# A change to a kernel

A Trainium2 kernel in raw Bass. Each change is traced through the code before it is run; then its result is given, and at the end why.

## The inputs

From the reference program:

~~~python
kernel_name = 'mk_prb_d1_jaxref_r4_2f3741'
_drawn_inputs = setup_inputs
def setup_inputs(seed: int=0):
    np.random.seed(seed)
    _w = jnp.asarray
    def _L0_attn_setup():
        import jax, jax.numpy as jnp
        import numpy as np
        B, N, C, H = (8, 1024, 256, 16)
        D = C // H
        EPS = 1e-12
        def _l2norm(x):
            n = jnp.sqrt(jnp.sum(x * x, axis=-1, keepdims=True))
            return x / jnp.maximum(n, EPS)
        key = jax.random.key(seed)
        ks = jax.random.split(key, 5)
        return {'x': jax.random.normal(ks[0], (B, N, C), dtype=jnp.float32), 'qkv_w': jax.random.normal(ks[1], (C, 3 * C), dtype=jnp.float32) * 0.02, 'qkv_b': jax.random.normal(ks[2], (3 * C,), dtype=jnp.float32) * 0.02, 'proj_w': jax.random.normal(ks[3], (C, C), dtype=jnp.float32) * 0.02, 'proj_b': jax.random.normal(ks[4], (C,), dtype=jnp.float32) * 0.02}
    _L0_attn_in = _L0_attn_setup()
    def _L0_ffn_setup():
        import jax, jax.numpy as jnp
        import numpy as np
        HIDDEN = 256
        INTER = 1024
        key = jax.random.key(seed)
        k1, k2, k3, k4, k5 = jax.random.split(key, 5)
        hidden_states = jax.random.normal(k1, (4, 512, HIDDEN), dtype=jnp.float32)
        W1 = jax.random.normal(k2, (HIDDEN, INTER), dtype=jnp.float32) * (1.0 / np.sqrt(HIDDEN))
        b1 = jax.random.normal(k3, (INTER,), dtype=jnp.float32) * 0.02
        W2 = jax.random.normal(k4, (INTER, HIDDEN), dtype=jnp.float32) * (1.0 / np.sqrt(INTER))
        b2 = jax.random.normal(k5, (HIDDEN,), dtype=jnp.float32) * 0.02
        return {'hidden_states': hidden_states, 'W1': W1, 'b1': b1, 'W2': W2, 'b2': b2}
    _L0_ffn_in = _L0_ffn_setup()
    _d = {'L0_attn_x': _L0_attn_in['x'], 'L0_attn_qkv_w': _L0_attn_in['qkv_w'], 'L0_attn_qkv_b': _L0_attn_in['qkv_b'], 'L0_attn_proj_w': _L0_attn_in['proj_w'], 'L0_attn_proj_b': _L0_attn_in['proj_b'], 'L0_ffn_W1': _L0_ffn_in['W1'], 'L0_ffn_b1': _L0_ffn_in['b1'], 'L0_ffn_W2': _L0_ffn_in['W2'], 'L0_ffn_b2': _L0_ffn_in['b2']}
    _x0 = _d['L0_attn_x']
    _d['L0_attn_x'] = jax.random.normal(jax.random.fold_in(jax.random.key(seed), 1), (8, 1024, 256), dtype=_x0.dtype)
    del _x0
    return _d
def setup_inputs(seed=0):
    import zlib
    import numpy as np
    out = dict(_drawn_inputs(seed))
    spreads = {}
    factors = {'L0_attn_proj_b': 6.418, 'L0_ffn_b1': 8.0, 'L0_ffn_b2': 6.418}
    for name, (base, spread) in spreads.items():
        noise = np.random.default_rng([zlib.crc32(name.encode()), seed]).standard_normal(out[name].shape)
        drawn = base * np.exp(spread * noise) if base else spread * noise
        out[name] = jnp.asarray(drawn.astype(out[name].dtype))
    for name, factor in factors.items():
        out[name] = (out[name] * factor).astype(out[name].dtype)
    return out
~~~

## The kernel

This version passes the check below. Parts that the changes do not touch are left out, as marked.

~~~python
from contextlib import ExitStack
import numpy as np
import concourse.bass as bass
import concourse.mybir as mybir
F32, F32R = mybir.dt.float32, mybir.dt.float32r
ACT = mybir.ActivationFunctionType
ALU = mybir.AluOpType
AXIS = mybir.AxisListType
P = 128
BATCHES, TOKENS, C = 8, 1024, 256
HEADS = 16
D = C // HEADS
INTER = 1024
HALF = TOKENS // 2
TILES = HALF // P
PAIR = 2
PAIRS = TILES // PAIR
KC = C // P
JC = INTER // P
LN_EPS = 1e-5
# ... lines 21 to 27 stand in the diff
MOVES = GROUPS * GROUPS
def build(nc, x, qkv_w, qkv_b, proj_w, proj_b, w1, b1, w2, b2, out):
    x_halves = x.rearrange("b (u p t) c -> (b u) p (t c)", u=2, p=P)
    out_halves = out.rearrange("b (u p t) c -> (b u) p (t c)", u=2, p=P)
    ctx = ExitStack()
    with ctx:
        def sb(name, shape, dtype=F32):
            return ctx.enter_context(nc.sbuf_tensor(name, shape, dtype))
        def bank(name):
            return ctx.enter_context(nc.psum_tensor(name, [P, 512], F32))
        def sem(name):
            return ctx.enter_context(nc.semaphore(name))
        w1_hi, w1_lo = (sb(f"w1_{n}", [P, KC, INTER], F32R) for n in ("hi", "lo"))
        w2_hi, w2_lo = (sb(f"w2_{n}", [P, JC, C], F32R) for n in ("hi", "lo"))
        wqk_hi, wqk_lo = (sb(f"wqk_{n}", [P, KC, 2 * C], F32R) for n in ("hi", "lo"))
# ... lines 43 to 52 stand in the diff
        xn = sb("xn", [P, TILES, C])
        xn_hi, xn_lo = (sb(f"xn_{n}", [P, 2, TILES, C], F32R) for n in ("hi", "lo"))
        blocks = sb("blocks", [P, 2, GROUPS, KC, PAIRS, BLOCK, PAIR])
        x_blocks, q_blocks = blocks[:, 0], blocks[:, 1]
        xT_hi, xT_lo = (sb(f"xT_{n}", [P, 2, KC, HALF], F32R) for n in ("hi", "lo"))
# ... lines 58 to 60 left out
        qk_sq = sb("qk_sq", [P, 2, 2 * C])
# ... lines 62 to 66 left out
        kv_hi, kv_lo = (sb(f"kv_{n}", [P, KC, P], F32R) for n in ("hi", "lo"))
        m_hi, m_lo = (sb(f"m_{n}", [P, KC, C], F32R) for n in ("hi", "lo"))
        ln_parts = sb("ln_parts", [P, TILES, 6])
# ... lines 70 to 82 stand in the diff
        wv_raw, proj_raw = wvp_raw[:, 0], wvp_raw[:, 1]
        w_bank = [bank(f"w_bank{k}") for k in range(2)]
        v_bank = [bank(f"v_bank{k}") for k in range(2)]
        o_bank = [bank(f"o_bank{k}") for k in range(2)]
# ... lines 87 to 93 stand in the diff
        y_loaded = [sem(f"y_loaded{u}") for u in range(2)]
# ... lines 95 to 115 stand in the diff
        xT_hi_done, xT_lo_done = sem("xT_hi_done"), sem("xT_lo_done")
        qk_ready, qk_copied, qk_sq_done, qk_ss_done = (sem(f"qk_{n}") for n in ("ready", "copied", "sq_done", "ss_done"))
        qk_v_done, qk_sd_done, qk_y0_done, qk_e1_done, qk_e2_done, qk_rn_done = (
            sem(f"qk_{n}_done") for n in ("v", "sd", "y0", "e1", "e2", "rn"))
        k_done, q_done = sem("k_done"), sem("q_done")
        k_hi_done, k_lo_done = sem("k_hi_done"), sem("k_lo_done")
        g_done = sem("g_done")
        q_transposed, q_moved = sem("q_transposed"), sem("q_moved")
        qT_hi_done, qT_lo_done = sem("qT_hi_done"), sem("qT_lo_done")
        h_ready, h_done, h_lo_done = (sem(n) for n in ("h_ready", "h_done", "h_lo_done"))
# ... lines 126 to 132 left out
        def wait(eng, semaphore, count):
            if not (isinstance(count, int) and count <= 0):
                eng.wait_ge(semaphore, count)
# ... lines 136 to 139 left out
        def by_tile(columns):
            return columns.rearrange("f (a p b) -> f a b p", a=PAIRS, b=PAIR)
        def in_pairs(columns):
            return columns.rearrange("f (a b p) -> f a b p", a=PAIRS, b=PAIR)
        def part_columns(part):
            return (slice(None), slice(None), slice(part * 2 * P, (part + 1) * 2 * P))
# ... lines 146 to 158 left out
                end(b, b == BATCHES - 1)
        block = ctx.enter_context(nc.Block())
        @block.sync
# ... lines 162 to 177 stand in the diff
                sp.dma_start(x_sb[:, u, :, :].rearrange("p t c -> p (t c)"), x_halves[s]).then_inc(x_loaded[u], 16)
            def load_y(b, u):
                if isinstance(b, int) and b == 0:
                    sp.wait_ge(w1_ready, PARTS)
                wait(sp, stored[u], 16 * b)
# ... lines 183 to 192 left out
            def move_q(s, u):
                wait(sp, q_transposed, s + 1)
                move(q_blocks, qT_lo[:, u].bitcast(F32), q_moved)
# ... lines 196 to 206 stand in the diff
                sp.wait_ge(xn_split_done, 2)
                sp.wait_ge(xT_ready, 2 * KC)
                move_x(2)
# ... lines 210 to 234 left out
        def _(pool):
            def split_xn(s, u):
                wait(pool, g_done, s - 1)
                wait(pool, xn_hi_done, s + 1)
                nc.gpsimd.tensor_tensor(xn_lo[:, u], xn_of(s), xn_hi[:, u].bitcast(F32),
                                        ALU.subtract).then_inc(xn_split_done, 1)
            def add_bias(b, u):
                wait(pool, y_loaded[u], 16 * (b + 1))
# ... lines 243 to 283 stand in the diff
                pool.wait_ge(bias_o_loaded, 32)
                nc.gpsimd.tensor_tensor(bias_out[:], bias_out[:], bias_ffn, ALU.add).then_inc(bias_out_ready, 1)
                pool.wait_ge(wvp_loaded, 32)
                nc.gpsimd.tensor_copy(proj_hi[:], proj_raw).then_inc(wvp_hi_ready, 1)
                pool.wait_ge(wvp_hi_ready, 1)
                nc.gpsimd.tensor_tensor(proj_lo[:], proj_raw, proj_hi[:].bitcast(F32),
                                        ALU.subtract).then_inc(wvp_ready, 1)
# ... lines 291 to 306 left out
        def _(act):
            def copy(to, what):
                return nc.scalar.activation(to, what, ACT.Copy)
            def ln_sqrt(s):
# ... lines 311 to 317 stand in the diff
                elif not (isinstance(s, int) and s == 1):
                    wait(act, x_transposed, s - 2)
                    wait(act, xn_split_done, s)
                to = xn_of(s)
# ... lines 322 to 336 stand in the diff
                    copy(xT_hi[:, u, k, :], xT_raw[:, k, :]).then_inc(xT_hi_done, 1)
            def qk_out(s, t):
                wait(act, qk_ready, TILES * s + t + 1)
                wait(act, qk_ss_done, TILES * s + t - 1)
                nc.scalar.activation(qk_sq[:, t % 2, :], v_bank[t % 2][:], ACT.Square).then_inc(qk_sq_done, 1)
                if t == 0:
                    wait(act, q_transposed, s)
                    wait(act, k_lo_done, s)
                copy(qk[:, t, :], v_bank[t % 2][:]).then_inc(qk_copied, 1)
            def qk_sqrt(s):
                wait(act, qk_v_done, s + 1)
                nc.scalar.activation(qk_sd[:], qk_v[:], ACT.Sqrt).then_inc(qk_sd_done, 1)
# ... lines 349 to 352 left out
            def h_high(s, j):
                wait(act, h_ready, JC * s + j + 1)
                nc.scalar.activation(h_hi[:, j % RING, :], w_bank[j % 2][:], ACT.Relu).then_inc(h_done, 1)
            def qT_high(s, u):
                wait(act, q_moved, 16 * MOVES * (s + 1))
                for k in range(KC):
                    half = (slice(None), u, k)
                    copy(qT_hi[half], qT_lo[half].bitcast(F32)).then_inc(qT_hi_done, 1)
# ... lines 361 to 363 left out
            def m_high(b):
                wait(act, m_ready, b + 1)
                copy(m_hi[:], g_bank[:].rearrange("p (k n) -> p k n", k=KC)).then_inc(m_hi_done, 1)
            def w1_high(part):
                cols = part_columns(part)
                act.wait_ge(w1_raised, part + 1)
                copy(w1_hi[cols], w1_raw[cols]).then_inc(w1_hi_ready, 1)
            def w2_high(part):
# ... lines 372 to 428 stand in the diff
                h_high(s, 4)
                if not last:
                    ln_sqrt(s + 2)
# ... lines 432 to 434 left out
                if not last:
                    xn_high(s + 2, u)
                h_high(s, 5)
# ... lines 438 to 445 stand in the diff
                    qk_out(s + 1, 3)
                    h_high(s + 1, 0)
                    qk_sqrt(s + 1)
                if u == 1:
# ... lines 450 to 455 stand in the diff
                pass
            all_batches(act, opening, half, end)
        @block.vector
        def _(dve):
            def less(to, whole, high):
                return nc.vector.tensor_tensor(to, whole, high.bitcast(F32), ALU.subtract)
            def rsqrt(s, v, sd, y0, e, to, sd_done, y0_done, e1_done, e2_done, to_done):
                wait(dve, sd_done, s + 1)
                nc.vector.reciprocal(y0, sd).then_inc(y0_done, 1)
                wait(dve, y0_done, s + 1)
                nc.vector.tensor_tensor(e, v, y0, ALU.mult).then_inc(e1_done, 1)
                wait(dve, e1_done, s + 1)
                nc.vector.scalar_tensor_tensor(e, e, -0.5, y0, ALU.mult, ALU.mult).then_inc(e2_done, 1)
                wait(dve, e2_done, s + 1)
                nc.vector.scalar_tensor_tensor(to, e, 1.5, y0, ALU.add, ALU.mult).then_inc(to_done, 1)
                wait(dve, to_done, s + 1)
            def variance(s, b, u):
                first = is_first(s)
# ... lines 474 to 477 left out
                for t in range(TILES):
                    if first and t == TILES // 2:
                        wait(dve, x_loaded[0], 16)
                    done = nc.vector.bn_stats(ln_parts[:, t, :], x_sb[:, u, t, :])
# ... lines 482 to 490 left out
                nc.vector.scalar_tensor_tensor(ln_dif[:], ln_dif[:], 0.25, ln_dif[:], ALU.mult,
                                               ALU.mult).then_inc(ln_terms_done, 1)
                wait(dve, ln_terms_done, s + 1)
                nc.vector.tensor_tensor(ln_v[:], ln_m2[:], ln_dif[:], ALU.add).then_inc(ln_v_done, 1)
                wait(dve, ln_v_done, s + 1)
            def spread(s):
                wait(dve, xn_done, s)
# ... lines 498 to 518 stand in the diff
                less(w1_lo[cols], w1_raw[cols], w1_hi[cols]).then_inc(w1_ready, 1)
            def transpose_blocks(to, token_major, done):
                for a in range(PAIRS):
                    pair = token_major[:, a * PAIR:(a + 1) * PAIR, :].rearrange("p b (k j c) -> p b k j c", k=KC, c=BLOCK)
                    last = nc.vector.transpose(to[:, :, :, a].rearrange("p j k c b -> p b k j c"), pair)
                last.then_inc(done, 1)
            def transpose_x(s):
                wait(dve, xn_done, s + 1)
                wait(dve, x_moved, 16 * MOVES * (s - 2))
                transpose_blocks(x_blocks, xn[:], x_transposed)
            def transpose_q(s):
# ... lines 530 to 540 stand in the diff
                    less(xT_lo[:, u, k, :], xT_raw[:, k, :], xT_hi[:, u, k, :]).then_inc(xT_lo_done, 1)
            def sum_squares(s, t):
                wait(dve, qk_sq_done, TILES * s + t + 1)
                nc.vector.tensor_reduce(qk_v[:, t, :], qk_sq[:, t % 2, :].rearrange("p (h d) -> p h d", d=D),
                                        AXIS.X, ALU.add).then_inc(qk_ss_done, 1)
# ... lines 546 to 548 left out
            def norms(s):
                wait(dve, qk_v_done, s + 1)
                rsqrt(s, qk_v[:], qk_sd[:], qk_y0[:], qk_e[:], qk_rn[:],
                      qk_sd_done, qk_y0_done, qk_e1_done, qk_e2_done, qk_rn_done)
                wait(dve, qk_copied, TILES * (s + 1))
            def divide(n, done):
                part = qk[:, :, n * C:(n + 1) * C].rearrange("p t (h d) -> p t h d", d=D)
                by = qk_rn[:, :, n * HEADS:(n + 1) * HEADS].unsqueeze(3).to_broadcast([P, TILES, HEADS, D])
                nc.vector.tensor_tensor(part, part, by, ALU.mult).then_inc(done, 1)
            def k_low(s):
                wait(dve, k_hi_done, s + 1)
                less(k_lo[:], qk[:, :, C:2 * C], k_hi[:]).then_inc(k_lo_done, 1)
            def qT_low(s, u):
                wait(dve, qT_hi_done, KC * (s + 1))
                half = (slice(None), u)
                less(qT_lo[half], qT_lo[half].bitcast(F32), qT_hi[half]).then_inc(qT_lo_done, 1)
            def h_low(s, j):
                r = j % RING
                wait(dve, h_done, JC * s + j + 1)
                nc.vector.scalar_tensor_tensor(h_lo[:, r, :], w_bank[j % 2][:], 0.0, h_hi[:, r, :].bitcast(F32),
                                               ALU.max, ALU.subtract).then_inc(h_lo_done, 1)
# ... lines 570 to 572 left out
            def mask_kv(b):
# ... lines 574 to 586 left out
            def add_ffn(b, n):
                wait(dve, y_ready, 2 * b + n + 1)
                wait(dve, y_set, 2 * b + 1)
                tiles = y_sb[:, 0, 2 * n:2 * n + 2, :].rearrange("p t c -> p (t c)")
                nc.vector.tensor_tensor(tiles, o_bank[n][:], tiles, ALU.add).then_inc(y_done, 1)
            def add_attention(b, n):
                u, pair = n // 2, n % 2
                wait(dve, o_ready, 4 * b + n + 1)
                if u == 0:
                    wait(dve, y_done, 2 * b + n + 1)
                else:
                    wait(dve, y_set, 2 * b + 2)
# ... lines 599 to 636 stand in the diff
                divide(0, q_done)
                transpose_q(0)
# ... lines 639 to 667 stand in the diff
                if ahead:
                    sum_squares(s + 1, 0)
                if not last:
# ... lines 671 to 673 left out
                if not last:
                    transpose_x(s + 2)
# ... lines 676 to 692 stand in the diff
                    h_low(s + 1, 1)
# ... lines 694 to 709 stand in the diff
            def product(to, left, right, first=True, last=True, shared=False):
                nc.tensor.matmul(to, left[0], right[0], start=first, stop=False, skip_group_check=shared)
                nc.tensor.matmul(to, left[0], right[1], start=False, stop=False, skip_group_check=shared)
                return nc.tensor.matmul(to, left[1], right[0], start=False, stop=last, skip_group_check=shared)
            def tile(t):
                return slice(t * P, (t + 1) * P)
# ... lines 716 to 731 stand in the diff
                    for t in range(TILES):
                        done = nc.tensor.transpose(first_banks[u][k][:, tile(t)], xn_of(s)[:, t, k * P:(k + 1) * P],
                                                   ident[:])
                    done.then_inc(xT_ready, 1)
            def query_key(s, u, t, batch=0):
                if t < 2 and u == 1:
                    wait(pe, o_done, 4 * batch - 3 + t)
                if t == 0:
                    if is_first(s):
                        pe.wait_ge(wqk_ready, 1)
                    wait(pe, xT_hi_done, KC * (s + 1))
                    wait(pe, xT_lo_done, KC * (s + 1))
                wait(pe, qk_copied, TILES * s + t - 1)
                for k in range(KC):
                    done = product(v_bank[t % 2][:],
                                   (of_tile(xT_hi[:, u, k, :], t), of_tile(xT_lo[:, u, k, :], t)),
                                   (wqk_hi[:, k, :], wqk_lo[:, k, :]), k == 0, k == KC - 1)
                done.then_inc(qk_ready, 1)
# ... lines 750 to 762 stand in the diff
                    wait(pe, w2_ready, j // 2 + 1)
                wait(pe, h_lo_done, JC * s + j + 1)
                r = j % RING
                for t in range(TILES):
# ... lines 767 to 771 left out
                    to = o_bank[t // 2][:, (t % 2) * C:(t % 2 + 1) * C]
                    done = product(to, (of_tile(h_hi[:, r, :], t), of_tile(h_lo[:, r, :], t)),
# ... lines 774 to 777 left out
            def gather(s, b, u):
# ... lines 779 to 783 left out
                for t in range(TILES):
                    for k in range(KC):
                        done = product(g_bank[:, k * C:(k + 1) * C],
# ... lines 787 to 790 left out
            def key_value(b):
                wait(pe, g_lo_done, b + 1)
                wait(pe, kv_sum_done, b)
                for g in range(KC):
                    heads = slice(g * P, (g + 1) * P)
                    for k in range(KC):
                        nc.tensor.matmul(kv_raw[:, g, :, :], wv_hi[:, k, heads], g_parts[:, k, :, heads],
                                         start=g == 0 and k == 0, stop=False, skip_group_check=True)
                        done = nc.tensor.matmul(kv_raw[:, g, 0, :], wv_lo[:, k, heads], g_hi[:, k, heads],
                                                start=False, stop=g == KC - 1 and k == KC - 1, skip_group_check=True)
                done.then_inc(kv_ready, 1)
            def project(b):
                wait(pe, kv_done, b + 1)
                for g in range(KC):
                    done = product(g_bank[:, g * C:(g + 1) * C], (kv_hi[:, g, :], kv_lo[:, g, :]),
                                   (proj_hi[:, g, :], proj_lo[:, g, :]))
                done.then_inc(m_ready, 1)
            def attend(b):
# ... lines 809 to 812 left out
                for t in range(2 * TILES):
# ... lines 814 to 818 left out
                    for g in range(KC):
                        done = product(bank_of[:, (t % 2) * C:(t % 2 + 1) * C],
# ... lines 821 to 823 left out
                    if t % 2:
                        done.then_inc(o_ready, 1)
# ... lines 826 to 840 stand in the diff
                        ffn_up(0, 0, j + AHEAD)
# ... lines 842 to 867 stand in the diff
                    if j + AHEAD < JC:
                        ffn_up(s, u, j + AHEAD)
# ... lines 870 to 876 left out
                    if j == 3 and ahead:
                        query_key(s + 1, 1 - u, 1, b)
                    if j == 4 and ahead:
# ... lines 880 to 890 stand in the diff
            all_batches(pe, opening, half, end)
INPUTS = {"L0_attn_x": "x", "L0_attn_qkv_w": "qkv_w", "L0_attn_qkv_b": "qkv_b", "L0_attn_proj_w": "proj_w",
# ... lines 893 to 905 left out
~~~

## The check

Each version is built for the chip and then run in the instruction-level simulator with its race detector on. The run must end, and the outputs must be finite and agree with the reference within bounds. A version can fail by a data race, a semaphore race, a deadlock, NaN or inf, wrong values, a read of memory that it has not written, or a refusal by the build. The simulator fills memory that was never written with NaN and refuses most reads of bytes that still belong to an earlier tile. The race detector takes semaphore waits and drains, with what follows from them, as order. Queue order serves between TensorE's matmuls and transposes, except in the row-tile case below; on another engine it does not order a compute instruction's write after an earlier compute instruction's read, whatever the distance. It also counts as data races, when nothing orders them, two engines on one PSUM bank and 32-partition quadrant, reads included; two matmuls from different row tiles of one tiling mode into one bank and quadrant; and two Pool instructions in which different Q7 cores both read or both write the same 16 partitions, the cores being counted from each operand's start partition. A wait on an engine's compute instruction covers its earlier compute instructions. Most reads of SBUF or PSUM bytes last written under another tensor's name are refused, padding included.

## Change 1, to the kernel above

~~~diff
--- before.py
+++ after.py
@@ -21,7 +21,6 @@
 NORM_EPS = 1e-12
 RING = 4
 PARTS = JC // 2
-SHIFT = 0.25
 AHEAD = 2
 BLOCK = 32
 GROUPS = P // BLOCK
@@ -43,10 +42,9 @@
         wv_hi, wv_lo = (sb(f"wv_{n}", [P, KC, C], F32R) for n in ("hi", "lo"))
         proj_hi, proj_lo = (sb(f"proj_{n}", [P, KC, C], F32R) for n in ("hi", "lo"))
         bias_out = sb("bias_out", [P, C])
-        bias_qkv = sb("bias_qkv", [1, 3 * C])
+        raise_rows = sb("raise_rows", [2, INTER + 3 * C])
         ident = sb("ident", [P, P])
-        neg_mean = sb("neg_mean", [P, P])
-        bias_weight = sb("bias_weight", [P, P])
+        raise_signs = sb("raise_signs", [2, P])
         head_mask = sb("head_mask", [P, KC, P])
         x_sb = sb("x_sb", [P, 2, TILES, C])
         y_sb = sb("y_sb", [P, 2, TILES, C])
@@ -70,13 +68,13 @@
         ln_sum, ln_dif, ln_m2, ln_mean = (sb(f"ln_{n}", [P, TILES]) for n in ("sum", "dif", "m2", "mean"))
         ln_v, ln_sd, ln_y0, ln_e, ln_rstd = (sb(f"ln_{n}", [P, TILES]) for n in ("v", "sd", "y0", "e", "rstd"))
         ln_offset = sb("ln_offset", [P, TILES])
+        positive = sb("positive", [P, 1])
         qk_v, qk_sd, qk_y0, qk_e, qk_rn = (sb(f"qk_{n}", [P, TILES, 2 * HEADS])
                                            for n in ("v", "sd", "y0", "e", "rn"))
         unread = sb("unread", [P, 1])
         w2_raw = sb("w2_raw", [P, JC, C])
         wvp_raw = sb("wvp_raw", [P, 2, KC, C])
         bias_ffn = kv[:].rearrange("p g n -> p (g n)")
-        bias_h = qk_sq[0:1].rearrange("p t n -> p (t n)")
         xn_first = xT_raw[:].rearrange("p k n -> p (k n)").rearrange("p (t c) -> p t c", t=TILES)
         wqk_raw = qk[:, 0:KC, :]
         w1_raw = y_sb[:].rearrange("p u t c -> p (u t c)").rearrange("p (k n) -> p k n", k=KC)
@@ -87,7 +85,8 @@
         g_bank = bank("g_bank")
         kv_bank = bank("kv_bank")
         first_banks = [o_bank, [g_bank, kv_bank]]
-        w1_raise = [one[:, 0:2 * P] for one in (g_bank, kv_bank, *v_bank)]
+        w1_raise = [(g_bank, kv_bank)[part // 2][:, part % 2 * 2 * P:(part % 2 + 1) * 2 * P] for part in range(PARTS)]
+        wqk_raise, wv_raise = v_bank[0][:], v_bank[1][:, 0:C]
         kv_raw = kv_bank[:].rearrange("p (g w n) -> p g w n", g=KC, w=2)
         x_loaded = [sem(f"x_loaded{u}") for u in range(2)]
         x_first_loaded = sem("x_first_loaded")
@@ -95,21 +94,20 @@
         w1_loaded = [sem(f"w1_loaded{part}") for part in range(PARTS)]
         w2_loaded = [sem(f"w2_loaded{n}") for n in range(2)]
         wqk_loaded, wvp_loaded = sem("wqk_loaded"), sem("wvp_loaded")
-        bias_h_loaded, bias_qkv_loaded, bias_o_loaded = (sem(f"bias_{n}_loaded") for n in ("h", "qkv", "o"))
+        rows_loaded, bias_o_loaded = sem("rows_loaded"), sem("bias_o_loaded")
         stored = [sem(f"stored{u}") for u in range(2)]
         const_set = sem("const_set")
         bias_out_ready = sem("bias_out_ready")
-        w1_raise_done, w1_raised, w1_hi_ready, w1_ready = (
-            sem(f"w1_{n}") for n in ("raise_done", "raised", "hi_ready", "lo_ready"))
-        wqk_raise_done, wqk_raised, wqk_hi_ready, wqk_ready = (
-            sem(f"wqk_{n}") for n in ("raise_done", "raised", "hi_ready", "lo_ready"))
-        wv_raise_done, wv_raised = sem("wv_raise_done"), sem("wv_raised")
+        raise_ready, signs_set = sem("raise_ready"), sem("signs_set")
+        w1_raised, w1_hi_ready, w1_ready = (sem(f"w1_{n}") for n in ("raised", "hi_ready", "lo_ready"))
+        wqk_raised, wqk_hi_ready, wqk_ready = (sem(f"wqk_{n}") for n in ("raised", "hi_ready", "lo_ready"))
+        wv_raised = sem("wv_raised")
         w2_hi_ready, w2_ready = sem("w2_hi_ready"), sem("w2_ready")
         wvp_hi_ready, wvp_ready = sem("wvp_hi_ready"), sem("wvp_ready")
         ln_parts_done, ln_sums_done, ln_terms_done = (sem(f"ln_{n}_done") for n in ("parts", "sums", "terms"))
         ln_v_done, ln_sd_done, ln_y0_done, ln_e1_done, ln_e2_done, ln_rstd_done = (
             sem(f"ln_{n}_done") for n in ("v", "sd", "y0", "e1", "e2", "rstd"))
-        ln_product_done, ln_offset_done = sem("ln_product_done"), sem("ln_offset_done")
+        ln_offset_done, xn_spread = sem("ln_offset_done"), sem("xn_spread")
         xn_done, xn_hi_done, xn_split_done = sem("xn_done"), sem("xn_hi_done"), sem("xn_split_done")
         y_set = sem("y_set")
         x_transposed, x_moved, xT_ready = sem("x_transposed"), sem("x_moved"), sem("xT_ready")
@@ -162,16 +160,14 @@
         def _(sp):
             for n, loaded in enumerate((x_first_loaded, x_loaded[0])):
                 sp.dma_start(x_sb[:, 0, 2 * n:2 * n + 2, :], x_halves[0][:, 2 * n * C:2 * (n + 1) * C]).then_inc(loaded, 16)
-            sp.dma_start(bias_h, b1.rearrange("(o n) -> o n", o=1)).then_inc(bias_h_loaded, 16)
             w1_by_chunk = w1.rearrange("(k p) n -> p k n", p=P)
             for part in range(PARTS):
                 cols = part_columns(part)
                 sp.dma_start(w1_raw[cols], w1_by_chunk[cols]).then_inc(w1_loaded[part], 16)
             w2_by_chunk = w2.rearrange("(j p) n -> p j n", p=P)
             sp.dma_start(w2_raw[:, 0:2], w2_by_chunk[:, 0:2]).then_inc(w2_loaded[0], 16)
+            sp.dma_start(wqk_raw, qkv_w[:, 0:2 * C].rearrange("(k p) n -> p k n", p=P)).then_inc(wqk_loaded, 16)
             sp.dma_start(x_sb[:, 1, :, :], x_halves[1]).then_inc(x_loaded[1], 16)
-            sp.dma_start(bias_qkv[:], qkv_b.rearrange("(o n) -> o n", o=1)).then_inc(bias_qkv_loaded, 16)
-            sp.dma_start(wqk_raw, qkv_w[:, 0:2 * C].rearrange("(k p) n -> p k n", p=P)).then_inc(wqk_loaded, 16)
             sp.dma_start(w2_raw[:, 2:JC], w2_by_chunk[:, 2:JC]).then_inc(w2_loaded[1], 16)
             def load_x(s, u):
                 wait(sp, xn_done, s - 1)
@@ -196,11 +192,11 @@
             def move_x(s):
                 wait(sp, x_transposed, s - 1)
                 move(x_blocks, xT_raw[:], x_moved)
+            sp.dma_start(wv_raw, qkv_w[:, 2 * C:3 * C].rearrange("(k p) n -> p k n", p=P)).then_inc(wvp_loaded, 16)
+            sp.dma_start(proj_raw, proj_w.rearrange("(k p) n -> p k n", p=P)).then_inc(wvp_loaded, 16)
             load_x(2, 0)
             sp.dma_start(bias_out[:], proj_b.partition_broadcast(P)).then_inc(bias_o_loaded, 16)
             sp.dma_start(bias_ffn[:], b2.partition_broadcast(P)).then_inc(bias_o_loaded, 16)
-            sp.dma_start(wv_raw, qkv_w[:, 2 * C:3 * C].rearrange("(k p) n -> p k n", p=P)).then_inc(wvp_loaded, 16)
-            sp.dma_start(proj_raw, proj_w.rearrange("(k p) n -> p k n", p=P)).then_inc(wvp_loaded, 16)
             load_x(3, 1)
             def opening():
                 load_x(4, 0)
@@ -243,41 +239,35 @@
                 nc.gpsimd.tensor_tensor(y_sb[:, u], y_sb[:, u],
                                         bias_out[:].unsqueeze(1).to_broadcast([P, TILES, C]),
                                         ALU.add).then_inc(y_set, 1)
-            def w1_low(part):
-                cols = part_columns(part)
-                pool.wait_ge(w1_hi_ready, part + 1)
-                nc.gpsimd.tensor_tensor(w1_lo[cols], w1_raw[cols], w1_hi[cols].bitcast(F32),
-                                        ALU.subtract).then_inc(w1_ready, 1)
             def w2_low(part):
                 rows = part_rows(part)
                 pool.wait_ge(w2_hi_ready, part + 1)
                 nc.gpsimd.tensor_tensor(w2_lo[rows], w2_raw[rows], w2_hi[rows].bitcast(F32),
                                         ALU.subtract).then_inc(w2_ready, 1)
             nc.gpsimd.memset(ident[:], 0.0).then_inc(const_set, 1)
-            nc.gpsimd.memset(bias_weight[:], 1.0 / (C * SHIFT)).then_inc(const_set, 1)
+            nc.gpsimd.memset(positive[:], 1.0).then_inc(const_set, 1)
             nc.gpsimd.memset(head_mask[:], 1.0).then_inc(const_set, 1)
-            nc.gpsimd.memset(neg_mean[:], -1.0 / C).then_inc(const_set, 1)
-            pool.wait_ge(const_set, 4)
+            nc.gpsimd.memset(raise_signs[:], 1.0).then_inc(signs_set, 1)
+            pool.wait_ge(signs_set, 1)
+            nc.gpsimd.affine_select(out=raise_signs[:], in_=raise_signs[:], compare_op=ALU.is_ge, fill=-1.0, base=0,
+                                    pattern=[[0, P]], channel_multiplier=-1).then_inc(signs_set, 1)
+            pool.wait_ge(const_set, 3)
             nc.gpsimd.affine_select(out=ident[:], in_=ident[:], compare_op=ALU.not_equal, fill=1.0, base=0,
                                     pattern=[[-1, P]], channel_multiplier=1).then_inc(const_set, 1)
             mask_blocks = head_mask[:].rearrange("p g (n d) -> p (g n) d", d=D)
             heads_of_chunk = P // D
             for g in range(KC):
                 part = mask_blocks[:, g * heads_of_chunk:(g + 1) * heads_of_chunk, :]
-                pool.wait_ge(const_set, 5 + 2 * g)
+                pool.wait_ge(const_set, 4 + 2 * g)
                 nc.gpsimd.affine_select(out=part, in_=part, compare_op=ALU.is_ge, fill=0.0, base=0,
                                         pattern=[[-D, heads_of_chunk], [0, D]],
                                         channel_multiplier=1).then_inc(const_set, 1)
-                pool.wait_ge(const_set, 6 + 2 * g)
+                pool.wait_ge(const_set, 5 + 2 * g)
                 nc.gpsimd.affine_select(out=part, in_=part, compare_op=ALU.is_ge, fill=0.0, base=D - 1,
                                         pattern=[[D, heads_of_chunk], [0, D]],
                                         channel_multiplier=-1).then_inc(const_set, 1)
             def opening():
-                w2_low(0)
-                pool.wait_ge(w1_ready, 2)
-                w1_low(2)
-                w1_low(3)
-                for part in range(1, PARTS):
+                for part in range(PARTS):
                     w2_low(part)
                 split_xn(0, 0)
                 split_xn(1, 1)
@@ -311,7 +301,7 @@
                 wait(act, ln_v_done, s + 1)
                 nc.scalar.activation(ln_sd[:], ln_v[:], ACT.Sqrt).then_inc(ln_sd_done, 1)
             def normalise(s, u):
-                wait(act, ln_offset_done, s + 1)
+                wait(act, ln_offset_done, s)
                 if isinstance(s, int) and s == 2:
                     wait(act, xT_ready, KC)
                     wait(act, xn_split_done, 1)
@@ -322,15 +312,16 @@
                 for t in range(TILES):
                     done = nc.scalar.activation(to[:, t, :], x_sb[:, u, t, :], ACT.Identity,
                                                 bias=ln_offset[:, t:t + 1], scale=ln_rstd[:, t:t + 1])
-                done.then_inc(xn_done, 1)
+                done.then_inc(xn_spread, 1)
+                wait(act, xn_spread, s + 1)
+                nc.scalar.activation(to[:, :, 0:1], to[:, :, 0:1], ACT.Identity, bias=1.0).then_inc(xn_done, 1)
             def xn_high(s, u):
                 wait(act, xn_done, s + 1)
                 wait(act, g_done, s - 1)
                 copy(xn_hi[:, u], xn_of(s)).then_inc(xn_hi_done, 1)
-            def xT_high_first(s, u):
-                for k in range(KC):
-                    wait(act, xT_ready, KC * s + k + 1)
-                    copy(by_tile(xT_hi[:, u, k, :]), in_pairs(first_banks[u][k][:])).then_inc(xT_hi_done, 1)
+            def xT_high_first(s, u, k):
+                wait(act, xT_ready, KC * s + k + 1)
+                copy(by_tile(xT_hi[:, u, k, :]), in_pairs(first_banks[u][k][:])).then_inc(xT_hi_done, 1)
             def xT_high(s, u):
                 wait(act, x_moved, 16 * MOVES * (s - 1))
                 for k in range(KC):
@@ -372,57 +363,63 @@
                 rows = part_rows(part)
                 act.wait_ge(w2_loaded[0 if part == 0 else 1], 16)
                 copy(w2_hi[rows], w2_raw[rows]).then_inc(w2_hi_ready, 1)
+            for part, (first, bias, weights) in enumerate(((0, b1, w1), (INTER, qkv_b, qkv_w))):
+                width = bias.shape[0]
+                act.dma_start(raise_rows[0:1, first:first + width],
+                              bias.rearrange("(o n) -> o n", o=1)).then_inc(rows_loaded, 16)
+                act.dma_start(raise_rows[1:2, first:first + width], weights[0:1, :]).then_inc(rows_loaded, 16)
             act.wait_ge(const_set, 2)
-            nc.scalar.activation(unread[:], bias_weight[:, 0:1], ACT.Sqrt)
+            nc.scalar.activation(unread[:], positive[:], ACT.Sqrt)
             ln_sqrt(0)
+            xT_high_first(0, 0, 0)
             w1_high(0)
-            xT_high_first(0, 0)
+            xT_high_first(0, 0, 1)
             w1_high(1)
+            h_high(0, 0)
             w2_high(0)
             w1_high(2)
-            h_high(0, 0)
-            w1_high(3)
-            h_high(0, 1)
             def opening():
+                h_high(0, 1)
+                w1_high(3)
                 w2_high(1)
-                ln_sqrt(1)
-                h_high(0, 2)
-                w2_high(2)
-                w2_high(3)
-                normalise(1, 1)
                 act.wait_ge(wqk_raised, 1)
                 copy(wqk_hi[:], wqk_raw).then_inc(wqk_hi_ready, 1)
+                h_high(0, 2)
+                xn_high(0, 0)
                 h_high(0, 3)
-                xT_high_first(1, 1)
-                xn_high(0, 0)
-                xn_high(1, 1)
+                w2_high(2)
+                ln_sqrt(1)
+                normalise(1, 1)
                 h_high(0, 4)
                 act.wait_ge(wqk_ready, 1)
                 qk_out(0, 0)
+                w2_high(3)
+                qk_out(0, 1)
                 ln_sqrt(2)
-                qk_out(0, 1)
                 h_high(0, 5)
                 normalise(2, 0)
                 qk_out(0, 2)
                 qk_out(0, 3)
+                xT_high_first(1, 1, 0)
+                xT_high_first(1, 1, 1)
+                qk_sqrt(0)
                 h_high(0, 6)
-                qk_sqrt(0)
+                xn_high(1, 1)
                 h_high(0, 7)
                 k_high(0)
                 qk_out(1, 0)
+                h_high(1, 0)
                 qk_out(1, 1)
-                h_high(1, 0)
                 xn_high(2, 0)
+                h_high(1, 1)
                 qk_out(1, 2)
-                h_high(1, 1)
                 qk_out(1, 3)
                 qk_sqrt(1)
                 xT_high(2, 0)
-                qT_high(0, 0)
             def half(b, s, u, last):
                 ahead = not (last and u == 1)
+                h_high(s, 2)
                 k_high(s)
-                h_high(s, 2)
                 h_high(s, 3)
                 if ahead:
                     qk_out(s + 1, 0)
@@ -438,8 +435,10 @@
                 if ahead:
                     qk_out(s + 1, 1)
                 h_high(s, 6)
-                qT_high(s, u)
-                if ahead:
+                if isinstance(s, int) and s == 1:
+                    qT_high(0, 0)
+                if ahead:
+                    qT_high(s, u)
                     qk_out(s + 1, 2)
                 h_high(s, 7)
                 if ahead:
@@ -450,6 +449,8 @@
                     m_high(b)
                 if ahead:
                     h_high(s + 1, 1)
+                else:
+                    qT_high(s, u)
                 if not last:
                     xT_high(s + 2, u)
             def end(b, last):
@@ -498,21 +499,22 @@
                 rsqrt(s, ln_v[:], ln_sd[:], ln_y0[:], ln_e[:], ln_rstd[:],
                       ln_sd_done, ln_y0_done, ln_e1_done, ln_e2_done, ln_rstd_done)
                 nc.vector.scalar_tensor_tensor(ln_offset[:], ln_mean[:], -1.0, ln_rstd[:], ALU.mult,
-                                               ALU.mult).then_inc(ln_product_done, 1)
-                wait(dve, ln_product_done, s + 1)
-                nc.vector.tensor_scalar(ln_offset[:], ln_offset[:], SHIFT, None, ALU.add).then_inc(ln_offset_done, 1)
+                                               ALU.mult).then_inc(ln_offset_done, 1)
             def normalise_first():
-                dve.wait_ge(ln_offset_done, 1)
+                rsqrt(0, ln_v[:], ln_sd[:], ln_y0[:], ln_e[:], ln_rstd[:],
+                      ln_sd_done, ln_y0_done, ln_e1_done, ln_e2_done, ln_rstd_done)
                 for t in range(TILES):
-                    done = nc.vector.tensor_scalar(xn[:, t, :], x_sb[:, 0, t, :], ln_rstd[:, t:t + 1],
-                                                   ln_offset[:, t:t + 1], ALU.mult, ALU.add)
-                done.then_inc(xn_done, 1)
+                    done = nc.vector.tensor_scalar(xn[:, t, :], x_sb[:, 0, t, :], ln_mean[:, t:t + 1],
+                                                   ln_rstd[:, t:t + 1], ALU.subtract, ALU.mult)
+                done.then_inc(xn_spread, 1)
+                dve.wait_ge(xn_spread, 1)
+                nc.vector.tensor_scalar(xn[:, :, 0:1], xn[:, :, 0:1], 1.0, None, ALU.add).then_inc(xn_done, 1)
+            def raised(weights, by):
+                return nc.vector.tensor_tensor(weights, weights, by.unsqueeze(1).to_broadcast(list(weights.shape)), ALU.add)
             def raise_w1(part):
-                cols = part_columns(part)
-                dve.wait_ge(w1_raise_done, part + 1)
-                nc.vector.tensor_tensor(w1_raw[cols], w1_raw[cols],
-                                        w1_raise[part].unsqueeze(1).to_broadcast([P, KC, 2 * P]),
-                                        ALU.add).then_inc(w1_raised, 1)
+                dve.wait_ge(raise_ready, 1)
+                dve.wait_ge(w1_loaded[part], 16)
+                raised(w1_raw[part_columns(part)], w1_raise[part]).then_inc(w1_raised, 1)
             def w1_low(part):
                 cols = part_columns(part)
                 dve.wait_ge(w1_hi_ready, part + 1)
@@ -530,11 +532,10 @@
                 wait(dve, q_done, s + 1)
                 wait(dve, q_moved, 16 * MOVES * s)
                 transpose_blocks(q_blocks, qk[:, :, 0:C], q_transposed)
-            def xT_low_first(s, u):
-                for k in range(KC):
-                    wait(dve, xT_hi_done, KC * s + k + 1)
-                    less(by_tile(xT_lo[:, u, k, :]), in_pairs(first_banks[u][k][:]),
-                         by_tile(xT_hi[:, u, k, :])).then_inc(xT_lo_done, 1)
+            def xT_low_first(s, u, k):
+                wait(dve, xT_hi_done, KC * s + k + 1)
+                less(by_tile(xT_lo[:, u, k, :]), in_pairs(first_banks[u][k][:]),
+                     by_tile(xT_hi[:, u, k, :])).then_inc(xT_lo_done, 1)
             def xT_low(s, u):
                 for k in range(KC):
                     wait(dve, xT_hi_done, KC * s + k + 1)
@@ -599,38 +600,42 @@
                 y = y_sb[:, u, 2 * pair:2 * pair + 2, :].rearrange("p t c -> p (t c)")
                 nc.vector.tensor_tensor(y, (o_bank if u else v_bank)[pair][:], y, ALU.add).then_inc(o_done, 1)
             variance(0, 0, 0)
-            spread(0)
             normalise_first()
             raise_w1(0)
             raise_w1(1)
+            xT_low_first(0, 0, 0)
             w1_low(0)
-            xT_low_first(0, 0)
+            xT_low_first(0, 0, 1)
+            w1_low(1)
             raise_w1(2)
-            raise_w1(3)
-            w1_low(1)
             h_low(0, 0)
             def opening():
-                variance(1, 0, 1)
+                raise_w1(3)
+                w1_low(2)
                 h_low(0, 1)
-                spread(1)
+                dve.wait_ge(wqk_loaded, 16)
+                raised(wqk_raw, wqk_raise).then_inc(wqk_raised, 1)
+                w1_low(3)
                 h_low(0, 2)
-                dve.wait_ge(wqk_raise_done, 1)
-                nc.vector.tensor_tensor(wqk_raw, wqk_raw, v_bank[0][:].unsqueeze(1).to_broadcast([P, KC, 2 * C]),
-                                        ALU.add).then_inc(wqk_raised, 1)
                 dve.wait_ge(wqk_hi_ready, 1)
                 less(wqk_lo[:], wqk_raw, wqk_hi[:]).then_inc(wqk_ready, 1)
+                dve.wait_ge(wvp_loaded, 32)
+                raised(wv_raw, wv_raise).then_inc(wv_raised, 1)
                 h_low(0, 3)
-                xT_low_first(1, 1)
-                variance(2, 1, 0)
+                variance(1, 0, 1)
+                spread(1)
                 h_low(0, 4)
                 sum_squares(0, 0)
-                spread(2)
+                variance(2, 1, 0)
                 sum_squares(0, 1)
                 h_low(0, 5)
-                transpose_x(2)
+                spread(2)
                 sum_squares(0, 2)
                 sum_squares(0, 3)
                 bound(0)
+                xT_low_first(1, 1, 0)
+                xT_low_first(1, 1, 1)
+                transpose_x(2)
                 h_low(0, 6)
                 norms(0)
                 divide(1, k_done)
@@ -639,29 +644,25 @@
                 h_low(0, 7)
                 k_low(0)
                 sum_squares(1, 0)
+                h_low(1, 0)
                 sum_squares(1, 1)
-                h_low(1, 0)
+                h_low(1, 1)
+                add_ffn(0, 0)
+                add_ffn(0, 1)
                 sum_squares(1, 2)
-                h_low(1, 1)
                 sum_squares(1, 3)
                 bound(1)
-                add_ffn(0, 0)
-                add_ffn(0, 1)
                 norms(1)
                 divide(1, k_done)
-                dve.wait_ge(wv_raise_done, 1)
-                nc.vector.tensor_tensor(wv_raw, wv_raw, kv_bank[:, 0:C].unsqueeze(1).to_broadcast([P, KC, C]),
-                                        ALU.add).then_inc(wv_raised, 1)
-                qT_low(0, 0)
             def half(b, s, u, last):
                 ahead = not (last and u == 1)
                 if ahead:
                     xT_low(s + 1, 1 - u)
-                k_low(s)
                 h_low(s, 2)
                 divide(0, q_done)
                 transpose_q(s)
                 h_low(s, 3)
+                k_low(s)
                 if not last:
                     variance(s + 2, b + 1, u)
                 h_low(s, 4)
@@ -676,17 +677,22 @@
                 h_low(s, 5)
                 if ahead:
                     sum_squares(s + 1, 1)
+                else:
+                    mask_kv(b)
                 h_low(s, 6)
-                qT_low(s, u)
-                if ahead:
+                if isinstance(s, int) and s == 1:
+                    qT_low(0, 0)
+                if ahead:
+                    qT_low(s, u)
                     sum_squares(s + 1, 2)
-                if u == 1:
-                    mask_kv(b)
+                    if u == 1:
+                        mask_kv(b)
                 h_low(s, 7)
                 if ahead:
                     sum_squares(s + 1, 3)
                     bound(s + 1)
                     h_low(s + 1, 0)
+                    norms(s + 1)
                 if u == 1:
                     m_low(b)
                 if ahead:
@@ -694,16 +700,12 @@
                     if u == 0:
                         add_ffn(b, 0)
                         add_ffn(b, 1)
-                        norms(s + 1)
-                        divide(1, k_done)
+                    divide(1, k_done)
+                else:
+                    qT_low(s, u)
             def end(b, last):
-                add_attention(b, 0)
-                add_attention(b, 1)
-                if not last:
-                    norms(2 * b + 2)
-                    divide(1, k_done)
-                add_attention(b, 2)
-                add_attention(b, 3)
+                for n in range(4):
+                    add_attention(b, n)
             all_batches(dve, opening, half, end)
         @block.tensor
         def _(pe):
@@ -716,16 +718,13 @@
             def of_tile(columns, t):
                 first = t // PAIR * P * PAIR + t % PAIR
                 return columns[:, first:(t // PAIR + 1) * P * PAIR:PAIR]
-            def column_raise(to, weights, bias):
-                for k in range(KC):
-                    nc.tensor.matmul(to, neg_mean[:], weights[:, k, :], start=k == 0, stop=False)
-                return nc.tensor.matmul(to, bias_weight[0:1, :], bias, start=False, stop=True)
-            def raise_w1(part):
-                pe.wait_ge(w1_loaded[part], 16)
-                if part == 0:
-                    pe.wait_ge(bias_h_loaded, 16)
-                cols = part_columns(part)
-                column_raise(w1_raise[part], w1_raw[cols], bias_h[:, cols[2]]).then_inc(w1_raise_done, 1)
+            def raises():
+                pe.wait_ge(signs_set, 2)
+                pe.wait_ge(rows_loaded, 64)
+                for first, to in ((0, g_bank[:]), (2 * C, kv_bank[:]), (INTER, wqk_raise), (INTER + 2 * C, wv_raise)):
+                    done = nc.tensor.matmul(to, raise_signs[:], raise_rows[:, first:first + to.shape[1]],
+                                            start=True, stop=True)
+                done.then_inc(raise_ready, 1)
             def transpose_x(s, u):
                 wait(pe, xn_done, s + 1)
                 for k in range(KC):
@@ -750,13 +749,24 @@
             def ffn_up(s, u, j):
                 if is_first(s):
                     wait(pe, w1_ready, j // 2 + 1)
-                    if j == 0:
-                        wait(pe, xT_lo_done, KC)
                 wait(pe, h_lo_done, JC * s + j - 1)
                 for k in range(KC):
                     done = product(w_bank[j % 2][:],
                                    (w1_hi[:, k, tile(j)], w1_lo[:, k, tile(j)]),
                                    (xT_hi[:, u, k, :], xT_lo[:, u, k, :]), k == 0, k == KC - 1)
+                done.then_inc(h_ready, 1)
+            def ffn_up_first():
+                pe.wait_ge(w1_hi_ready, 1)
+                for k in range(KC):
+                    pe.wait_ge(xT_hi_done, k + 1)
+                    nc.tensor.matmul(w_bank[0][:], w1_hi[:, k, tile(0)], xT_hi[:, 0, k, :], start=k == 0, stop=False)
+                    if k == 0:
+                        pe.wait_ge(w1_ready, 1)
+                    nc.tensor.matmul(w_bank[0][:], w1_lo[:, k, tile(0)], xT_hi[:, 0, k, :], start=False, stop=False)
+                for k in range(KC):
+                    pe.wait_ge(xT_lo_done, k + 1)
+                    done = nc.tensor.matmul(w_bank[0][:], w1_hi[:, k, tile(0)], xT_lo[:, 0, k, :], start=False,
+                                            stop=k == KC - 1)
                 done.then_inc(h_ready, 1)
             def ffn_down(s, batch, u, j):
                 if is_first(s):
@@ -826,15 +836,13 @@
             def keep_warm(count):
                 for _ in range(count):
                     nc.tensor.matmul(w_bank[0][:, 0:P], ident[:], ident[:], start=True, stop=True)
-            pe.wait_ge(const_set, 5)
-            keep_warm(17)
-            raise_w1(0)
-            raise_w1(1)
+            pe.wait_ge(const_set, 4)
+            keep_warm(8)
+            raises()
+            keep_warm(4)
             transpose_x(0, 0)
-            raise_w1(2)
-            raise_w1(3)
-            for j in range(AHEAD):
-                ffn_up(0, 0, j)
+            ffn_up_first()
+            ffn_up(0, 0, 1)
             def opening():
                 for j in range(JC):
                     if j + AHEAD < JC:
@@ -842,26 +850,23 @@
                     else:
                         ffn_up(1, 1, j + AHEAD - JC)
                     ffn_down(0, 0, 0, j)
-                    if j == 0:
-                        pe.wait_ge(w1_raised, PARTS)
-                        pe.wait_ge(wqk_loaded, 16)
-                        pe.wait_ge(bias_qkv_loaded, 16)
-                        column_raise(v_bank[0][:], wqk_raw, bias_qkv[:, 0:2 * C]).then_inc(wqk_raise_done, 1)
-                    if j == 1:
-                        transpose_x(1, 1)
                     if j == 2 or j == 3:
+                        if j == 2:
+                            pe.wait_ge(wqk_raised, 1)
+                            pe.wait_ge(wv_raised, 1)
                         query_key(0, 0, 2 * j - 4)
                         query_key(0, 0, 2 * j - 3)
+                    if j == 3:
+                        pe.wait_ge(w1_raised, PARTS)
+                        transpose_x(1, 1)
                     if j == 5:
                         query_key(1, 1, 0)
-                        query_key(1, 1, 1)
                     if j == 6:
                         gather(0, 0, 0)
+                        query_key(1, 1, 1)
+                    if j == 7:
                         query_key(1, 1, 2)
-                    if j == 7:
                         query_key(1, 1, 3)
-                        pe.wait_ge(wvp_loaded, 32)
-                        column_raise(kv_bank[:, 0:C], wv_raw, bias_qkv[:, 2 * C:3 * C]).then_inc(wv_raise_done, 1)
             def half(b, s, u, last):
                 ahead = not (last and u == 1)
                 for j in range(JC):
@@ -880,11 +885,11 @@
                         query_key(s + 1, 1 - u, 2, b)
                     if j == 5 and ahead:
                         query_key(s + 1, 1 - u, 3, b)
-                    if j == 4 and u == 1:
+                    if j == (4 if ahead else 3) and u == 1:
                         if isinstance(b, int) and b == 0:
                             pe.wait_ge(wvp_ready, 2)
                         key_value(b)
-                    if j == 6 and u == 1:
+                    if j == (6 if ahead else 5) and u == 1:
                         project(b)
             def end(b, last):
                 attend(b)
~~~

### Trace

**Step 1, the diff in order.**
- `SHIFT` goes. `raise_rows [2,1792]`, `raise_signs [2,P]` and `positive` replace `bias_qkv`, `neg_mean`, `bias_weight` and `bias_h`.
- `w1_raise` uses g_bank and kv_bank; `wqk_raise` is v_bank[0], `wv_raise` is v_bank[1].
- New semaphores: `rows_loaded`, `raise_ready`, `signs_set`, `xn_spread`. `ln_product_done` and the `*_raise_done` ones go.
- SP: weight loads move earlier.
- Pool: `const_set` counts fall by one; w1_low leaves Pool.
- ACT: four row DMAs, a second activation in `normalise`, a new opening order, and qT_high and k_high moved.
- DVE: `normalise_first`, `raised`, a new opening order; norms, qT_low, k_low and mask_kv moved.
- PE: `raises`, `ffn_up_first`, later query_key and transpose_x, last-half key_value and project one step earlier.

**Step 2, algebra.** Normalised rows sum to 0 over C, and column 0 gains 1.0, so the sum is 1. `raise_signs`: value -p >= 0 keeps 1.0 at p=0 and fills -1.0 at p=1. The matmul yields r = bias - w[0,:] on all 128 partitions. The output is xn·W + w[0] + r·1 = xn·W + bias. The same identity serves q, k, v and FFN, as all take the raised xn.

**Step 3, raises.** Slices: 0..511 to g_bank, 512..1023 to kv_bank, 1024..1535 to v_bank[0], 1536..1791 to v_bank[1][:,0:256]. Rows are 1024+768=1792 wide. Four DMAs give 64, and `rows_loaded, 64` needs all of them. `signs_set, 2` follows the affine_select. Each matmul has start=True in its own bank. The last increments `raise_ready`, and a wait on it covers the earlier three. Parts 0,1 read g_bank halves and 2,3 kv_bank halves; the broadcast shape is [P,2,256].

**Step 4, when are those banks overwritten?** transpose_x(1,1) writes g/kv after `pe.wait_ge(w1_raised, PARTS)`. query_key(0,0,0) and (0,0,1) write v_bank after `wqk_raised` and `wv_raised`. transpose_x(0,0) uses o_bank. DVE reads v_bank with no fresh wait, but passed `raise_ready` in raise_w1(0). No bank is shared at once.

**Step 5, const_set.** Three memsets give 3, ident 4, then waits 4,5,6,7 and a final 8. ACT needs 2 (ident, positive), PE needs 4. Could a reader still wait for the old 9? None is printed; mask_kv's body is left out. head_mask precedes Pool's `wvp_ready`, which PE awaits before key_value(0), so no such wait would be needed.

**Step 6, LN bookkeeping.** `ln_offset_done` is now 1 after spread(1), and normalise(s) waits s: 1 for s=1, 2 for s=2, consistent through the last. normalise_first reads ln_mean after variance's `ln_v_done` wait, which covers earlier DVE writes. `xn_spread`: DVE makes 1; ACT makes 2 only after `ln_offset_done` 1, itself after DVE's wait. ACT then waits s+1=2 before the in-place add, and only that add raises xn_done.

Was the removed `ln_product_done` wait guarding ln_mean from the next variance? Before variance(2) finishes, DVE waits on its own newer statistics (`ln_terms_done`, and the ones its name list gives for parts and sums); a wait on a newer instruction covers the offset's read. The exact ln_mean line is left out. ln_offset and ln_rstd are rewritten only after `xn_done, s`.

**Step 7, start of FFN.** ACT: xT_high k=0, w1_high(0), xT_high k=1, w1_high(1), h_high(0,0). DVE: raises 0,1, xT_low k=0, w1_low(0), xT_low k=1, w1_low(1), raise 2, h_low(0,0). PE's ffn_up_first needs w1_hi 1, xT_hi 1, w1_ready 1, xT_hi 2, xT_lo 1, 2: all precede h_high(0,0). ffn_up(0,0,1) needs w1_ready 1. ffn_up(0,0,2) needs h_lo_done 1 and w1_ready 2, reached. The six products are all present, with start only at the first.

**Step 8, opening by hand.** j=1: h_lo_done 2 follows w1_low(2). j=2: ffn_up 4 needs h_lo_done 3; DVE passes wqk raise, w1_low(3), h_low 2, while ACT does w1_high(3), w2_high(1), wqk_hi, h_high 2. wv raise needs only SP's early loads and wqk_hi. j=3: query_key tile 2 needs qk_copied 1; ACT reaches qk_out(0,0) after normalise(1), which needs variance(1), spread(1) on DVE after h_low(0,3). Both are free. transpose_x(1,1) then has xn_done 2.

j=5: query_key(1,1,0) needs xT_lo_done 4; DVE gives it after bound(0), with ACT's xT_high_first ahead of qk_sqrt. normalise(2) needs xn_split_done 1, which Pool gives after w2_high(3), already issued. j=6: gather needs k_low(0), after h_low(0,7), whose ffn_up was at j=5. j=7 needs h_lo_done 8. DVE's add_ffn waits y_set, from Pool and SP work (partly left out) that no visible line makes depend on the later DVE instructions. No cycle shows.

**Step 9, shared buffers.** w1_raw lies in y_sb: load_y waits `w1_ready, PARTS`, now four DVE increments. wqk_raw lies in qk: qk_out(0,0) follows `wqk_ready`. xn_first lies in xT_raw: move_x(2) waits xn_split_done 2 and xT_ready 4.

**Step 10, qT_high(0,0) moved to half s=1.** Can move_q(1) meet its 16*MOVES wait? transpose_q(1) waits `q_moved, 16*MOVES*1` first, so the first 256 come only from move_q(0). move_q next writes qT_lo half 0 after transpose_q(2), past add_attention(0,*).

**Step 11, halves.** k_low(s) now follows h_low(s,3), whose ffn_up is issued at j=1; gather's j is left out. qk_out(s+1,0) waits k_lo_done, and ACT has issued h_high(s,3) by then. norms before m_low: qk_sqrt precedes m_high on ACT, so no cycle. Last half: key_value at j=3 needs g_low, whose place after h_low 4 is left out; ffn_up 5 is already issued. mask_kv after h_low 5 feeds project at j=5.

**Step 12, legality and space.** Net SBUF growth is 7168+512+4-3072-1024 = 3588 bytes; the total cannot be formed exactly. Pool touches only SBUF. Immediate bias 1.0 is an allowed ScalarE operand: the Trainium skill's ScalarE page gives scale and bias as immediates or pointers.

**Step 13, weighing.** No fault follows from a printed line. Riskiest is query_key's reuse of v_bank while raises are read, closed by `pe.wait_ge(wv_raised, 1)`. Residual doubt lies in left-out waits and gather's place. The forecast is a pass.

Verdict before the run: it passes the check (chance of passing: 80 in 100).

### Result

The version passed the check. It also gave the right result on a Trainium2 chip.

## Why change 1 passed

A near version deadlocked:

~~~text
DeadlockException: Deadlock detected!
simulate(): machine quiescent with 53 timeline(s) still parked — deadlock:
  core 0 I-1051: parked on SemWait { wait: SyncWait { sync_type: semaphore, id: 172, ant_name: Some("h_done"), wait_mode: sem_ge_imm, wait_value: Some(5), wait_reg: None }, receive_overhead_ns: 7 }
  core 0 I-1826: parked on SemWait { wait: SyncWait { sync_type: semaphore, id: 153, ant_name: Some("qk_copied"), wait_mode: sem_ge_imm, wait_value: Some(1), wait_reg: None }, receive_overhead_ns: 29 }
[cut]
~~~

From that version to this one:

~~~diff
--- before.py
+++ after.py
@@ -302,5 +302,5 @@
                 nc.scalar.activation(ln_sd[:], ln_v[:], ACT.Sqrt).then_inc(ln_sd_done, 1)
             def normalise(s, u):
-                wait(act, ln_offset_done, s + 1)
+                wait(act, ln_offset_done, s)
                 if isinstance(s, int) and s == 2:
                     wait(act, xT_ready, KC)
~~~

The count most easily broken is `ln_offset_done`. `normalise_first` now calls `rsqrt` directly and `spread(0)` is gone, so half 0 no longer increments it: after `spread(1)` it stands at 1. `normalise` must therefore use `wait(act, ln_offset_done, s)`: 1 for s=1, 2 for s=2, 15 for s=15.

The near version kept `s + 1`. There `normalise(1)` waits for 2, which only `spread(2)` can supply. On ACT, `h_high(0, 4)` and `qk_out(0, 0)` stand behind that wait. On DVE, `h_low(0, 4)` stands before `spread(2)` and waits `h_done` 0+4+1=5. On PE, `query_key(0, 0, 2)` waits `qk_copied` 0+2-1=1. These are the two printed parks, `h_done` 5 and `qk_copied` 1. ACT's own park is not in the uncut lines, so that it is the root is likely by the message and certain by the one line that differs. Even without `h_low(0, 4)`, `spread(2)` waits `xn_done` 2, which `normalise(1)` supplies.

The kernel before the change called `spread(0)`, and so `s + 1` was right there. The deciding rule, that a wait's number must match the increments left before it, comes from the code.

The trace in hindsight. Step 6 decided it: "`ln_offset_done` is now 1 after spread(1), and normalise(s) waits s". Recounted, that holds through s=15. Step 8 puts `qk_out(0,0)` behind `normalise(1)` in ACT's order, which is the chain that the near version's message shows.

Step 2's algebra, step 5's 4 to 8, step 10's 256 and step 12's 3588 bytes also recount. Steps 5, 6, 8 and 11 leaned in part on lines left out: the body of `mask_kv`, the line that writes `ln_mean`, the Pool and SP work behind `y_set`, and the places of `gather` and g_low. The pass settles those doubts for the simulator, and the right result on the chip stands beside it.

To carry over. When a change takes the first iteration out of a helper that increments a semaphore, recount every wait on that semaphore from the remaining increments, and follow what stands behind that wait on the same engine.
